# Two-input Vector instructions rewritten as scalar_tensor_tensor across the preparation and first-layer blocks, with new ROUNDS boundaries

A Trainium2 kernel in raw Bass, reviewed for correctness before it was run.

## The reference

~~~python
import numpy as np
import jax
import jax.numpy as jnp
def _softmax(x, axis=-1):
    return jax.nn.softmax(x, axis=axis)
def _gelu(x):
    return jax.nn.gelu(x, approximate=True)
def _silu(x):
    return jax.nn.silu(x)
def _sigmoid(x):
    return jax.nn.sigmoid(x)
def _layernorm(x, axis=-1, eps=1e-05):
    m = jnp.mean(x, axis=axis, keepdims=True)
    v = jnp.var(x, axis=axis, keepdims=True)
    return (x - m) / jnp.sqrt(v + eps)
def _scatter_add(tgt, idx, src, axis=0):
    return tgt.at[idx].add(src)
def _segment_sum(src, seg, n):
    return jax.ops.segment_sum(src, seg, n)
kernel_name = 'mk_gnn_ffn_d1_gnn_r16_f12fc8'
def setup_inputs(seed: int=0):
    np.random.seed(seed)
    _w = jnp.asarray
    def _rec_inputs():
        import jax
        import jax.numpy as jnp
        _gk = jax.random.key(seed)
        x = -0.0003713 + 1 * jax.random.normal(jax.random.fold_in(_gk, 1), (6250, 256), jnp.float32)
        _s = jax.random.randint(jax.random.fold_in(_gk, 2), (50000,), 0, 6250, jnp.int32)
        _d = jax.random.randint(jax.random.fold_in(_gk, 3), (50000,), 0, 6250, jnp.int32)
        _loop = jnp.arange(6250, dtype=jnp.int32)
        src = jnp.concatenate([_s, _d, _loop])
        dst = jnp.concatenate([_d, _s, _loop])
        _o = jnp.argsort(dst, stable=True)
        src = src[_o]
        dst = dst[_o]
        edge_attr_4 = jax.random.uniform(jax.random.fold_in(_gk, 11), (106250, 4), jnp.float32, 0.0, 0.999999)
        return (x, src, dst, edge_attr_4)
    x, src, dst, edge_attr_4 = _rec_inputs()
    def _L0_gnn_setup():
        import jax, jax.numpy as jnp
        import numpy as np
        N_NODES = 3125
        N_EDGES = 20000
        HIDDEN = 256
        N_LAYERS = 5
        BN_EPS = 1e-05
        def _mpnn(x, edge_index, edge_attr, mlp_w, mlp_b, ew1, ew2, bn_g, bn_b):
            n = x.shape[0]
            row, col = (edge_index[0], edge_index[1])
            deg = jax.ops.segment_sum(jnp.ones((edge_index.shape[1],), x.dtype), col, num_segments=n)
            dinv = jnp.where(deg > 0, deg ** (-0.5), 0.0)
            norm = dinv[row] * dinv[col]
            h = x
            for l in range(N_LAYERS):
                edge_fea = jnp.concatenate([edge_attr[:, 3:] @ ew1[l], edge_attr[:, 0:3] @ ew2[l]], axis=-1)
                msg = norm[:, None] * (h[row] + edge_fea)
                agg = jax.ops.segment_sum(msg, col, num_segments=n)
                h = jax.nn.relu(jnp.concatenate([h, agg], axis=1) @ mlp_w[l] + mlp_b[l])
                mu = h.mean(axis=0)
                var = h.var(axis=0)
                h = (h - mu) * jax.lax.rsqrt(var + BN_EPS) * bn_g[l] + bn_b[l]
                if l != N_LAYERS - 1:
                    h = jax.nn.relu(h)
            return h
        key = jax.random.key(seed)
        ks = jax.random.split(key, 8)
        x = jax.random.normal(ks[0], (N_NODES, HIDDEN), dtype=jnp.float32)
        edge_index = jax.random.randint(ks[1], (2, N_EDGES), 0, N_NODES, dtype=jnp.int64)
        edge_attr = jax.random.uniform(ks[2], (N_EDGES, 4), dtype=jnp.float32)
        mlp_w = jax.random.normal(ks[3], (N_LAYERS, 2 * HIDDEN, HIDDEN), dtype=jnp.float32) * (1.0 / np.sqrt(2 * HIDDEN))
        mlp_b = jnp.zeros((N_LAYERS, HIDDEN), dtype=jnp.float32)
        ew1 = jax.random.normal(ks[4], (N_LAYERS, 1, HIDDEN // 2), dtype=jnp.float32)
        ew2 = jax.random.normal(ks[5], (N_LAYERS, 3, HIDDEN // 2), dtype=jnp.float32) * (1.0 / np.sqrt(3.0))
        bn_g = jnp.ones((N_LAYERS, HIDDEN), dtype=jnp.float32)
        bn_b = jnp.zeros((N_LAYERS, HIDDEN), dtype=jnp.float32)
        return {'x': x, 'edge_index': edge_index, 'edge_attr': edge_attr, 'mlp_w': mlp_w, 'mlp_b': mlp_b, 'ew1': ew1, 'ew2': ew2, 'bn_g': bn_g, 'bn_b': bn_b}
    _L0_gnn_all = _L0_gnn_setup()
    _L0_gnn_in = {k: v for k, v in _L0_gnn_all.items() if k in ('mlp_w', 'mlp_b', 'ew1', 'ew2', 'bn_g', 'bn_b')}
    del _L0_gnn_all
    def _L0_ffn_setup():
        import jax, jax.numpy as jnp
        import numpy as np
        B, S, D, F, E, K = (8, 128, 256, 1024, 8, 2)
        key = jax.random.key(seed)
        ks = jax.random.split(key, 10)
        s = 0.02
        return {'x': jax.random.normal(ks[0], (B, S, D), dtype=jnp.float32), 'Wr': jax.random.normal(ks[1], (D, E), dtype=jnp.float32) * s, 'W1s': jax.random.normal(ks[2], (D, F), dtype=jnp.float32) * s, 'b1s': jnp.zeros((F,), dtype=jnp.float32), 'W2s': jax.random.normal(ks[3], (F, D), dtype=jnp.float32) * s, 'b2s': jnp.zeros((D,), dtype=jnp.float32), 'W1p': jax.random.normal(ks[4], (E, D, F), dtype=jnp.float32) * s, 'b1p': jnp.zeros((E, F), dtype=jnp.float32), 'W2p': jax.random.normal(ks[5], (E, F, D), dtype=jnp.float32) * s, 'b2p': jnp.zeros((E, D), dtype=jnp.float32)}
    _L0_ffn_all = _L0_ffn_setup()
    _L0_ffn_in = {k: v for k, v in _L0_ffn_all.items() if k in ('Wr', 'W1s', 'b1s', 'W2s', 'b2s', 'W1p', 'b1p', 'W2p', 'b2p')}
    del _L0_ffn_all
    return {'x': x, 'src': src, 'dst': dst, 'edge_attr_4': edge_attr_4, 'L0_gnn_mlp_w': _L0_gnn_in['mlp_w'], 'L0_gnn_mlp_b': _L0_gnn_in['mlp_b'], 'L0_gnn_ew1': _L0_gnn_in['ew1'], 'L0_gnn_ew2': _L0_gnn_in['ew2'], 'L0_gnn_bn_g': _L0_gnn_in['bn_g'], 'L0_gnn_bn_b': _L0_gnn_in['bn_b'], 'L0_ffn_Wr': _L0_ffn_in['Wr'], 'L0_ffn_W1s': _L0_ffn_in['W1s'], 'L0_ffn_b1s': _L0_ffn_in['b1s'], 'L0_ffn_W2s': _L0_ffn_in['W2s'], 'L0_ffn_b2s': _L0_ffn_in['b2s'], 'L0_ffn_W1p': _L0_ffn_in['W1p'], 'L0_ffn_b1p': _L0_ffn_in['b1p'], 'L0_ffn_W2p': _L0_ffn_in['W2p'], 'L0_ffn_b2p': _L0_ffn_in['b2p']}
def reference(x, src, dst, edge_attr_4, L0_gnn_mlp_w, L0_gnn_mlp_b, L0_gnn_ew1, L0_gnn_ew2, L0_gnn_bn_g, L0_gnn_bn_b, L0_ffn_Wr, L0_ffn_W1s, L0_ffn_b1s, L0_ffn_W2s, L0_ffn_b2s, L0_ffn_W1p, L0_ffn_b1p, L0_ffn_W2p, L0_ffn_b2p):
    import jax
    import jax.numpy as jnp
    def _L0_gnn_ref(x, edge_index, edge_attr, mlp_w, mlp_b, ew1, ew2, bn_g, bn_b):
        import jax, jax.numpy as jnp
        import numpy as np
        N_NODES = 3125
        N_EDGES = 20000
        HIDDEN = 256
        N_LAYERS = 5
        BN_EPS = 1e-05
        def _mpnn(x, edge_index, edge_attr, mlp_w, mlp_b, ew1, ew2, bn_g, bn_b):
            n = x.shape[0]
            row, col = (edge_index[0], edge_index[1])
            deg = jax.ops.segment_sum(jnp.ones((edge_index.shape[1],), x.dtype), col, num_segments=n)
            dinv = jnp.where(deg > 0, deg ** (-0.5), 0.0)
            norm = dinv[row] * dinv[col]
            h = x
            for l in range(N_LAYERS):
                edge_fea = jnp.concatenate([edge_attr[:, 3:] @ ew1[l], edge_attr[:, 0:3] @ ew2[l]], axis=-1)
                msg = norm[:, None] * (h[row] + edge_fea)
                agg = jax.ops.segment_sum(msg, col, num_segments=n)
                h = jax.nn.relu(jnp.concatenate([h, agg], axis=1) @ mlp_w[l] + mlp_b[l])
                mu = h.mean(axis=0)
                var = h.var(axis=0)
                h = (h - mu) * jax.lax.rsqrt(var + BN_EPS) * bn_g[l] + bn_b[l]
                if l != N_LAYERS - 1:
                    h = jax.nn.relu(h)
            return h
        return _mpnn(x, edge_index, edge_attr, mlp_w, mlp_b, ew1, ew2, bn_g, bn_b)
    def _L0_ffn_ref(x, Wr, W1s, b1s, W2s, b2s, W1p, b1p, W2p, b2p):
        import jax, jax.numpy as jnp
        import numpy as np
        B, S, D, F, E, K = (8, 128, 256, 1024, 8, 2)
        gelu = lambda t: jax.nn.gelu(t, approximate=False)
        shared = gelu(x @ W1s + b1s) @ W2s + b2s
        rw = jax.nn.softmax(x @ Wr, axis=-1)
        topw, topi = jax.lax.top_k(rw, K)
        topw = topw / jnp.sum(topw, axis=-1, keepdims=True)
        mask = jnp.sum(jax.nn.one_hot(topi, E, dtype=topw.dtype) * topw[..., None], axis=-2)
        h = gelu(jnp.einsum('bsd,edf->bsef', x, W1p) + b1p)
        priv = jnp.einsum('bsef,efd->bsed', h, W2p) + b2p
        routed = jnp.einsum('bsed,bse->bsd', priv, mask)
        return shared + routed
    edge_index = jnp.stack([src, dst])
    x = x + _L0_gnn_ref(_layernorm(x, axis=-1), edge_index, edge_attr_4, L0_gnn_mlp_w, L0_gnn_mlp_b, L0_gnn_ew1, L0_gnn_ew2, L0_gnn_bn_g, L0_gnn_bn_b)
    x = x + _L0_ffn_ref(_layernorm(x, axis=-1)[None], L0_ffn_Wr, L0_ffn_W1s, L0_ffn_b1s, L0_ffn_W2s, L0_ffn_b2s, L0_ffn_W1p, L0_ffn_b1p, L0_ffn_W2p, L0_ffn_b2p)[0]
    return x
_drawn_inputs = setup_inputs
def setup_inputs(seed=0):
    import zlib
    import numpy as np
    out = dict(_drawn_inputs(seed))
    spreads = {'L0_gnn_mlp_b': (0.0, 0.1),
     'L0_gnn_bn_g': (1.0, 0.2),
     'L0_gnn_bn_b': (0.0, 0.1),
     'L0_ffn_b1s': (0.0, 0.358),
     'L0_ffn_b2s': (0.0, 0.1),
     'L0_ffn_b1p': (0.0, 0.474),
     'L0_ffn_b2p': (0.0, 0.1)}
    factors = {}
    for name, (base, spread) in spreads.items():
        noise = np.random.default_rng([zlib.crc32(name.encode()), seed]).standard_normal(out[name].shape)
        drawn = base * np.exp(spread * noise) if base else spread * noise
        out[name] = jnp.asarray(drawn.astype(out[name].dtype))
    for name, factor in factors.items():
        out[name] = (out[name] * factor).astype(out[name].dtype)
    return out
~~~

## The kernel before

This version passed the check below.

Parts that the change does not touch are left out, as marked.

~~~python
from contextlib import ExitStack
import concourse.bass as bass
from concourse import mybir
F32 = mybir.dt.float32
BF16 = mybir.dt.bfloat16
I32 = mybir.dt.int32
ALU = mybir.AluOpType
ACT = mybir.ActivationFunctionType
AX_X = mybir.AxisListType.X
ds = bass.ds
P = 128
K = 4
GG = 4
R = 4
PARTS = 3
MINS = 1
EPS = 1e-5
FAR = 1000000
WIN = 20
LAGS = 4
def build(nc, x, src, dst, attr, mlp_w, mlp_b, ew1, ew2, bn_g, bn_b,
          wr, w1s, b1s, w2s, b2s, w1p, b1p, w2p, b2p, out):
    N, D = x.shape
    E = src.shape[0]
    L = mlp_w.shape[0]
    X = wr.shape[1]
    F = w1s.shape[1]
    A = attr.shape[1]
    KD = D // P
    KF = F // P
    NT = -(-N // P)
    LAST = N - (NT - 1) * P
    NP = NT * P
    NC = -(-E // P)
    CB = -(-NC // P)
    COLS = CB * P
    FULLC = E // P
    REST = E - FULLC * P
    MAXG = -(-NC // K) + GG + 1
    HW = PARTS * D
    W0 = HW + 2
    AP3 = PARTS * A
    TB = 2
    TOK = TB * P
    EACH = -(-N // TOK)
    MAXB = 2 * N // TOK + X
    NTR = NT // 3
    NU = NTR + 1
    CELLS = P * NT * P
    ROOM = CELLS + P
    LOOK = LAGS * WIN
    WIN_MAX = (E - (P - 1) * WIN - LOOK) // P
    ROUNDS = (7, 10, WIN)
    assert NT % 3 == 1 and NTR % 4 == 0 and WIN_MAX > 0
    assert KD == 2 and NC + K * (MINS + GG + 2) < COLS and REST > 0 and L >= 3
    assert (NT - 1) % 4 == 0 and NT * X <= 512
    rows0 = nc.dram_tensor("rows0", (NP, W0 // 2), I32).ap()
    rows = nc.dram_tensor("rows", (NP, HW), BF16).ap()
    attr_rows = nc.dram_tensor("attr_rows", (P, COLS * A), F32).ap()
    dense = nc.dram_tensor("dense", (NTR * ROOM, 1), BF16).ap()
    expert_in = nc.dram_tensor("expert_in", ((MAXB + 1) * TOK, D), F32).ap()
    expert_out = nc.dram_tensor("expert_out", (MAXB * TOK, D), F32).ap()
    with ExitStack() as ctx:
        def sb(name, shape, dt=F32):
            return ctx.enter_context(nc.sbuf_tensor(name, shape, dt))
        def sem(name):
            return ctx.enter_context(nc.semaphore(name))
        bank = ctx.enter_context(nc.psum_tensor("bank", [P, 8, 512], F32))
        feat_t = sb("feat_t", [P, KD, NP])
        resid = sb("resid", [P, NT, D])
        ident = sb("ident", [P, P])
        iota_row = sb("iota_row", [P, P])
        dinv = sb("dinv", [P, NT])
        zero = sb("zero", [P, 512], BF16)
# ... lines 75 to 82 left out
        attr_col = arena[:, 2 * COLS:(2 + A) * COLS].rearrange("p (c a) -> p c a", a=A)
        iota_bf = arena[:, (2 + A) * COLS:(2 + A) * COLS + P // 2].bitcast(BF16)
        SET = KD * F + KF * D
        sets = sb("sets", [P, 3 * SET + 1024])
# ... lines 87 to 89 left out
        times = sets[:, 3 * SET + 2 * NTR * WIN:3 * SET + 2 * NTR * WIN + NTR * WIN // 2].bitcast(BF16)\
            .rearrange("p (i j) -> p i j", j=WIN)
        high_parts = resid[:, :, :].rearrange("p t d -> p (t d)").bitcast(BF16).rearrange("p (t d) -> p t d", d=2 * D)
        def w1_set(s):
            return sets[:, s * SET:s * SET + KD * F].rearrange("p (k f) -> p k f", k=KD)
# ... lines 95 to 107 left out
        hi_i = dst_int.rearrange("p b e -> p (b e)")
        lo_b = stage(COLS // 2).bitcast(BF16)
        hi_b = stage(COLS // 2).bitcast(BF16)
        hi_half = stage(COLS)
        low_parts = sets[:, 0:NT * D // 2].bitcast(BF16).rearrange("p (t d) -> p t d", d=D)
# ... lines 113 to 135 left out
        CG = 8
        RADIX = NT + 1
# ... lines 138 to 145 left out
        WS = NTR * LOOK
        def look(n):
            return feat_t[:, 1, n * WS:(n + 1) * WS].rearrange("p (i j) -> p i j", j=LOOK)
        ROOM_W = ROOM // P
# ... lines 150 to 158 left out
        PAIRS = NTR * LAGS * WIN * (WIN - 1) // 2
# ... lines 160 to 201 left out
        HALF = NT // 14 * 7 + 7
# ... lines 203 to 235 left out
        TURNS = list(turns())
# ... lines 237 to 242 left out
        def place_edges(dve, i):
# ... lines 244 to 246 left out
            to = {"dst": dst_col[:, col], "src": src_col[:, col], "attr": attr_col[:, col, a]}[what]
            dve.tensor_copy(to, bank[:, i % 4, 0:P]).then_inc(placed, 1)
        def loop(engine, n, body):
            body(0)
# ... lines 251 to 307 left out
        COUNT_STEPS = -(-NC // (2 * CG))
        assert COUNT_STEPS >= NT
        with nc.Block() as block:
# ... lines 311 to 328 left out
            def _(pool):
# ... lines 330 to 334 left out
                pool.iota(iota_row[:], [[1, P]], 0, 0, **imp).then_inc(consts, 1)
                pool.iota(iota_bf, [[1, P]], 0, 0, **imp).then_inc(consts, 1)
                pool.iota(tile_at, [[P, NT]], 0, 0, **imp).then_inc(consts, 1)
                pool.iota(tile_at_end, [[P, NT]], P, 0, **imp).then_inc(consts, 1)
# ... lines 339 to 359 left out
            def _(dve):
                n = [0]
                def link(ins):
                    n[0] += 1
                    ins.then_inc(prep_v, 1)
                    dve.wait_ge(prep_v, n[0])
                dve.memset(dst_int, FAR).then_inc(padded, 1)
# ... lines 367 to 410 left out
                dve.tensor_scalar(src_hi, src_w, 7, None, ALU.arith_shift_right)
                link(dve.tensor_tensor(off_w, dst_w, triples(neg_base[:], 2).unsqueeze(2).to_broadcast([P, NTR, LOOK]),
                                       ALU.add))
                link(dve.scalar_tensor_tensor(cell, src_lo, float(NT * P), off_w, ALU.mult, ALU.add))
                link(dve.scalar_tensor_tensor(cell, src_hi, float(P), cell, ALU.mult, ALU.add))
                link(dve.tensor_scalar(valid, off_w, 0.0, None, ALU.is_ge))
                link(dve.scalar_tensor_tensor(valid, off_w, float(P), valid, ALU.is_lt, ALU.mult))
                link(dve.scalar_tensor_tensor(cell, cell, trash[:], valid, ALU.subtract, ALU.mult))
                link(dve.tensor_scalar(cell, cell, trash[:], None, ALU.add))
                link(dve.tensor_tensor(clash, cell[:, :, here], cell[:, :, 2 * WIN:3 * WIN], ALU.is_equal))
                link(dve.tensor_tensor(same, dst_w[:, :, here], dst_w[:, :, 3 * WIN:4 * WIN], ALU.is_equal))
                link(dve.tensor_tensor(clash, clash, same, ALU.add))
                link(dve.tensor_tensor(clash, clash, valid[:, :, here], ALU.mult))
                link(dve.tensor_tensor(same, dst_w[:, :, here], dst_w[:, :, WIN + 1:2 * WIN + 1], ALU.is_gt))
                link(dve.tensor_tensor(clash, clash, same, ALU.add))
                link(dve.tensor_reduce(clashes[:], clash, AX_X, ALU.add))
                dve.tensor_copy(clashes_b[:], clashes[:]).then_inc(clash_ready, 1)
                for j in range(1, WIN):
                    last = dve.tensor_tensor(equal_of(j).rearrange("p i (d j) -> p i d j", j=j),
                                             cell[:, :, :].rearrange("p i (d j) -> p i d j", j=WIN)[:, :, :, 0:j],
                                             cell[:, :, WIN + j:WIN + j + 1].unsqueeze(3).to_broadcast([P, NTR, LAGS, j]),
                                             ALU.is_equal)
                link(last)
                dve.memset(same[:, :, 0], 0.0)
# ... lines 435 to 440 left out
                link(dve.tensor_tensor(light[:], light[:], fits[:], ALU.mult))
                link(dve.scalar_tensor_tensor(same, cell[:, :, here], trash[:],
                                              light[:].unsqueeze(2).to_broadcast([P, NTR, WIN]), ALU.subtract, ALU.mult))
                dve.tensor_scalar(scatter_at, same, trash[:], None, ALU.add).then_inc(scatter_ready, 1)
                dve.wait_ge(x_in[1], 32)
                tile_stats(dve, HALF, NT, prep_v)
                n[0] += NT - HALF
                dve.wait_ge(prep_v, n[0])
                for t in range(NT):
                    last = dve.bn_aggr(ln_mv[:, t, :], ln_stats[:, t, :])
                link(last)
                dve.tensor_scalar(ln_std[:], ln_mv[:, :, 1], EPS, None, ALU.add).then_inc(root_in, 1)
                dve.wait_ge(root_out, 1)
                link(dve.reciprocal(ln_rstd[:], ln_std[:]))
                dve.scalar_tensor_tensor(ln_shift[:], ln_mv[:, :, 0], -1.0, ln_rstd[:], ALU.mult, ALU.mult)\
                    .then_inc(ln_ready, 1)
                for q in range(4):
                    dve.wait_ge(dense_zero[q], 16 * 4)
                dve.sem_inc(first_norm.placed, 2)
                def count(t, s):
                    for h in range(2):
                        dve.wait_ge(counted, 2 * t + h + 1)
                        dve.tensor_tensor(hot_lo[h], iota_bf.unsqueeze(1).to_broadcast([P, CG, P]),
                                          lo_b[:, ds(t * (2 * CG) + h * CG, CG)].unsqueeze(2).to_broadcast([P, CG, P]),
                                          ALU.is_equal).then_inc(hot_ready, 1)
                    dve.tensor_tensor(hot_hi[:, :, 0:NT], iota_bf[:, 0:NT].unsqueeze(1).to_broadcast([P, CG, NT]),
                                      hi_b[:, ds(t * (2 * CG) + CG, CG)].unsqueeze(2).to_broadcast([P, CG, NT]),
                                      ALU.is_equal).then_inc(hot_ready, 1)
                    if not isinstance(t, int) or t < NT:
                        first_norm.place(dve, t, s)
                tile_pairs(dve, count, COUNT_STEPS - NT)
                dve.wait_ge(counted, 2 * COUNT_STEPS + 3)
                link(dve.tensor_copy(deg_steps, bank[:, 4, 0:RADIX]))
                link(dve.tensor_tensor(deg1, deg_steps[:, 0:NT], deg_steps[:, 1:RADIX], ALU.subtract))
                link(dve.scalar_tensor_tensor(deg, deg1, 0.5, bank[:, 7, 0:NT], ALU.mult, ALU.add))
                dve.tensor_scalar(deg_some, deg, 0.0, None, ALU.is_gt)
                dve.tensor_scalar(deg1, deg, 1.0, None, ALU.max).then_inc(root_in, 1)
                dve.wait_ge(root_out, 2)
                link(dve.reciprocal(deg_inv, deg_root))
                link(dve.tensor_tensor(dinv[:], deg_inv, deg_some, ALU.mult))
                dve.tensor_tensor(row0_scale, ln_rstd[:], dinv[:], ALU.mult)
                dve.tensor_tensor(row0_shift, ln_shift[:], dinv[:], ALU.mult)
            @block.scalar
            def _(act):
                act.wait_ge(starts_ready, 1)
                for i in range(NTR):
                    at = act.value_load(starts_i[0:1, i:i + 1], min_val=P, max_val=WIN_MAX * P)
                    for flat, into in ((dst, dst_w), (src, src_w)):
                        from_here = flat[ds(at - WIN, (P - 1) * WIN + LOOK)]
# ... lines 490 to 496 left out
                def count(t, s):
# ... lines 498 to 500 left out
                    gated(act)
                    for c in range(CG):
                        last = act.activation(step_hi[:, c, 0:RADIX], iota_row[:, 0:RADIX], ACT.Sign,
                                              bias=hi_half[:, ds(t * (2 * CG) + c, 1)], scale=-1.0)
                    last.then_inc(step_ready, 1)
                tile_pairs(act, count, COUNT_STEPS - NT)
# ... lines 507 to 509 left out
            def _(pe):
# ... lines 511 to 522 left out
                def count(t, s):
                    if not isinstance(t, int) or t < NT:
                        first_norm.turn(pe, t, s)
                    for h in range(2):
                        pe.wait_ge(hot_ready, 3 * t + 2 * h + 1)
                        if h == 0:
                            pe.wait_ge(step_ready, t + 1)
# ... lines 530 to 547 left out
        row0_mid = sem("row0_mid")
        row0_lo = sem("row0_lo")
        row0_stored = sem("row0_stored")
        attr_stored = sem("attr_stored")
# ... lines 552 to 561 left out
        NR0 = -(-NT // 4)
        row0_f = row_out
        high_words = resid[:, :, :].bitcast(I32)
        low_words = sets[:, 0:NT * D // 2].bitcast(I32).rearrange("p (t d) -> p t d", d=D // 2)
        with nc.Block() as block:
            @block.sync
            def _(sp):
# ... lines 569 to 572 left out
                with nc.allow_non_contiguous_dma(reason="one word a row"):
                    sp.dma_start(rows0[:, HW // 2:W0 // 2].rearrange("(t p) a -> p t a", p=P),
                                 dinv[:].bitcast(I32).unsqueeze(2)).then_inc(row0_stored, 16)
                for i in range(NR0):
                    nt = min(4, NT - i * 4)
                    sp.wait_ge(row0_lo, i + 1)
                    to = rows0[i * 4 * P:(i * 4 + nt) * P, :].rearrange("(t p) d -> p t d", p=P)
                    sp.dma_start(to[:, :, 0:D], high_words[:, i * 4:i * 4 + nt, :]).then_inc(row0_stored, 16)
                    sp.dma_start(to[:, :, D:HW // 2], low_words[:, i * 4:i * 4 + nt, :]).then_inc(row0_stored, 16)
                sp.wait_ge(placed, len(TURNS))
                sp.dma_start(attr_rows, arena[:, 2 * COLS:(2 + A) * COLS]).then_inc(attr_stored, 16)
                sp.wait_ge(params_in, 48)
                sp.wait_ge(row0_stored, 16 * (2 * NR0 + 1))
                sp.wait_ge(attr_stored, 16)
            @block.vector
            def _(dve):
                def link(ins):
                    plan_links[0] += 1
                    ins.then_inc(plan_v, 1)
                    dve.wait_ge(plan_v, plan_links[0])
                def whole(i):
                    if i >= 2:
                        dve.wait_ge(row0_lo, i - 1)
                        dve.wait_ge(row0_mid, i - 1)
                    for u in range(min(4, NT - i * 4)):
                        t = i * 4 + u
                        last = dve.tensor_scalar(row0_f[:, i % 2, u, :], resid[:, t, :], row0_scale[:, t:t + 1],
                                                 row0_shift[:, t:t + 1], ALU.mult, ALU.add)
                    last.then_inc(row0_v, 1)
                def rest(i):
                    nt = min(4, NT - i * 4)
                    dve.wait_ge(row0_v, i + 1)
                    dve.wait_ge(row0_hi, i + 1)
                    dve.tensor_tensor(row0_f[:, i % 2, 0:nt, :], row0_f[:, i % 2, 0:nt, :],
                                      high_parts[:, i * 4:i * 4 + nt, 0:D], ALU.subtract).then_inc(row0_rest, 1)
                def low(i):
                    nt = min(4, NT - i * 4)
                    dve.wait_ge(row0_mid, i + 1)
                    dve.tensor_tensor(low_parts[:, i * 4:i * 4 + nt, :], row0_f[:, i % 2, 0:nt, :],
                                      high_parts[:, i * 4:i * 4 + nt, D:2 * D], ALU.subtract).then_inc(row0_lo, 1)
                whole(0)
                rest(0)
                for i in range(1, NR0):
                    whole(i)
                    rest(i)
                    low(i - 1)
                low(NR0 - 1)
                dve.memset(edge_w[:], 0.0).then_inc(edge_w_zero, 1)
                dve.memset(edge_sum_t[:], 0.0).then_inc(edge_w_zero, 1)
                dve.memset(edge_mix[:], 0.0).then_inc(edge_w_zero, 1)
                for i in range(2 * CB, len(TURNS)):
                    place_edges(dve, i)
                shift = K.bit_length() - 1
                def groups(into, last, first):
                    w = into.shape[1]
                    link(dve.scalar_tensor_tensor(span[:, 0:w], last, float(K), first, ALU.add, ALU.subtract))
                    link(dve.tensor_copy(span_i[:, 0:w], span[:, 0:w]))
                    link(dve.tensor_scalar(span_i[:, 0:w], span_i[:, 0:w], shift, None, ALU.arith_shift_right))
                    link(dve.tensor_copy(into, span_i[:, 0:w]))
                def heads(ap):
                    return ap[:, 0:NT:3]
# ... lines 634 to 646 left out
                chosen(base_b[:], triples(neg_base[:], 1), follows)
                link(dve.tensor_tensor(base_m[:], triples(neg_base[:], 2), triples(neg_base[:], 1), ALU.subtract))
                link(dve.tensor_tensor(base_m[:], base_m[:], heavy, ALU.mult))
                link(dve.tensor_tensor(base_m[:], base_m[:], triples(neg_base[:], 1), ALU.add))
                groups(n_2, triples(last_c, 1), start_2)
                link(dve.tensor_tensor(n_2, n_2, light[:], ALU.subtract))
                link(dve.tensor_scalar(n_2, n_2, -1.0, 1.0, ALU.add, ALU.max))
                link(dve.scalar_tensor_tensor(start_3, n_2, float(K), start_2, ALU.mult, ALU.add))
                link(dve.tensor_scalar(start_3, start_3, float(K), None, ALU.add))
                link(dve.tensor_tensor(start_3, start_3, triples(first_z, 2), ALU.subtract))
                link(dve.tensor_tensor(start_3, start_3, light[:], ALU.mult))
                link(dve.tensor_tensor(start_3, start_3, triples(first_z, 2), ALU.add))
# ... lines 659 to 676 left out
            def _(act):
# ... lines 678 to 682 left out
                def middle(i):
                    nt = min(4, NT - i * 4)
                    act.wait_ge(row0_rest, i + 1)
                    act.activation(high_parts[:, i * 4:i * 4 + nt, D:2 * D], row0_f[:, i % 2, 0:nt, :], ACT.Copy)\
                        .then_inc(row0_mid, 1)
# ... lines 688 to 705 left out
        GW = W0 + AP3 + 2
        assert NT * D // 2 == graph(NT * D // 2).shape[1]
        GOT0 = R * K * GW // 2
        GOT = R * K * HW // 2
# ... lines 710 to 721 left out
        DENSE_PARTS = (0, 12, 24, 34, NT)
        EARLY = DENSE_PARTS[1]
        MIX = (3, 6)
        ROW_BANKS = (4, 5, 6, 3)
# ... lines 726 to 732 left out
        MIX_AT = (2 + A) * COLS + P // 2
# ... lines 734 to 743 left out
        BT = 4
        NB = NT // BT + 1
        NPAIR = NT // 2 + 1
        WA = D + AP3
# ... lines 748 to 754 left out
        EW = NTR * WIN
        LG = 4
        NL = WIN // LG
        HALF_W = WIN // 2
# ... lines 759 to 842 left out
        MAX_ALL = L * NT * MAXG
        FILL = 8 * P
        slots_zero = sem("slots_zero")
        with nc.Block() as block:
            @block.sync
            def _(sp):
# ... lines 849 to 859 left out
                def layer(l, first, final):
# ... lines 861 to 881 left out
                    for i in range(NB - 1):
# ... lines 883 to 885 left out
                        to = rows[i * BT * P:(i * BT + nt) * P, :].rearrange("(t p) d -> p t d", p=P)
                        sp.dma_start(to[:, :, 0:2 * D], high_parts[:, i * BT:i * BT + nt, :]).then_inc(rows_stored[i % 4], 16)
                        sp.dma_start(to[:, :, 2 * D:HW], low_parts[:, i * BT:i * BT + nt, :]).then_inc(rows_stored[i % 4], 16)
                sp.sem_inc(landed, R)
                load(0)
# ... lines 891 to 896 left out
                for rows_of, count in fill:
                    for a in range(0, count, FILL):
                        u = min(FILL, count - a) // P
                        sp.dma_start(rows_of[a:a + u * P, :].rearrange("(p u) d -> p u d", u=u),
                                     zero[:].bitcast(F32).unsqueeze(1).to_broadcast([P, u, D])).then_inc(slots_zero, 16)
                        n += 1
                        sp.wait_ge(slots_zero, 16 * n)
# ... lines 904 to 940 left out
            def _(act):
# ... lines 942 to 1060 left out
                act.dma_start(dense_in_sb[:, 0:EARLY * P], dense_cells(0, 0, EARLY)).then_inc(dense_early, 16)
                act.dma_start(attr_got[:, 0:K, :].rearrange("p j a -> p (j a)"), attr_rows[:, 0:K * A])\
                    .then_inc(attr_in_ring, 16)
                in_layers(act, layer)
                act.wait_ge(dense_early, 16 * (L * NTR + 1))
            @block.vector
            def _(dve):
# ... lines 1068 to 1071 left out
                CHAIN = 4
                def layer(l, first, final):
# ... lines 1074 to 1085 left out
                    def ones(base, base_2=None):
                        now = dve.snap(g, min_val=0, max_val=MAX_ALL)
                        c = dve.snap(col, min_val=0, max_val=COLS - K)
                        at = now % R * K
                        dve.wait_ge(group_done, now + 1)
                        gated(dve)
                        dst_here = dst_col[:, ds(c, K)].unsqueeze(2).to_broadcast([P, K, P])
                        lanes = (iota_bf if first else bank[:, 7, 0:P]).unsqueeze(1).to_broadcast([P, K, P])
                        ins = dve.scalar_tensor_tensor(hot[:, ds(at, K), :], lanes, base, dst_here, ALU.subtract, ALU.is_equal)
                        if base_2 is not None:
                            ins = dve.scalar_tensor_tensor(hot_2[:, ds(at, K), :], lanes, base_2, dst_here,
                                                           ALU.subtract, ALU.is_equal)
                        if first:
                            dve.wait_ge(landed, now + (R + 1))
                            gated(dve)
                            dve.wait_ge(attr_in_ring, now * 16 + 32)
                            gated(dve)
                            here = got0[:, ds(at, K), :]
                            def attr_part(n):
                                return here[:, :, W0 + n * A:W0 + n * A + A]
                            def made(n):
                                dve.wait_ge(attr_v, now * 4 + n)
                                gated(dve)
                            def scaled(to):
                                return dve.tensor_tensor(to, attr_got[:, ds(at, K), :],
                                                         here[:, :, HW:W0].bitcast(F32).to_broadcast([P, K, A]), ALU.mult)
                            scaled(attr_rest[:, 0, :, :]).then_inc(attr_v, 1)
                            scaled(attr_part(0)).then_inc(attr_v, 1)
                            made(2)
                            for to in (attr_rest[:, 1, :, :], attr_part(1)):
                                dve.tensor_tensor(to, attr_rest[:, 0, :, :], attr_part(0), ALU.subtract).then_inc(attr_v, 1)
                            made(4)
                            ins = dve.tensor_tensor(attr_part(2), attr_rest[:, 1, :, :], attr_part(1), ALU.subtract)
                        ins.then_inc(hot_in, 1)
                        dve.reg_add(g, g, 1)
                        dve.reg_add(col, col, K)
                    def start_h(i, what):
                        c = dve.value_load(plan_h[:, ds(i + (what + 1) * NU, 1)], min_val=0, max_val=COLS)
                        dve.reg_mov(col, c)
                        return dve.value_load(plan_h[:, ds(i + what * NU, 1)], min_val=1, max_val=MAXG)
                    def take(t, b):
                        q = l * NT + t
                        dve.wait_ge(sum_done, q + 1)
                        dve.wait_ge(sum_turned, q + 1)
                        gated(dve)
                        if first:
                            edges = bank[:, 7, 0:AP3] if b == 0 else bank[:, 4, 0:AP3] if b == 1 else bank[:, 4, AP3:2 * AP3]
                            for to in (summed[:, D:WA], tile(edge_sum, t)):
                                if b == 5:
                                    dve.scalar_tensor_tensor(to, edges, dinv[:, ds(t, 1)], tile(edge_sum, t), ALU.mult, ALU.add)
                                else:
                                    dve.tensor_scalar(to, edges, dinv[:, ds(t, 1)], None, ALU.mult)
                        else:
                            dve.tensor_copy(summed[:, D:WA], tile(edge_sum, t))
# ... lines 1140 to 1186 left out
                    links = [0]
                    def link(ins):
                        links[0] += 1
                        ins.then_inc(stats_v, 1)
                        dve.wait_ge(stats_v, l * CHAIN + links[0])
                    link(stats_h(NTR, LAST, 1))
# ... lines 1193 to 1202 left out
                    dve.wait_ge(coeffs2, l + 1)
                    dve.tensor_tensor(bn_shift[:], tile(layer_s, l), bn_prod[:], ALU.subtract).then_inc(coeffs, 1)
                    def turned_pair(p, w):
                        dve.wait_ge(row_turned, l * NPAIR + p + 1)
                        gated(dve)
                        return bank[:, ROW_BANKS[p % 4], 0:w * D].rearrange("p (t d) -> p t d", t=w)
                    def rest(p):
# ... lines 1210 to 1215 left out
                        for u in range(w):
                            t = p * 2 + u
                            last = dve.scalar_tensor_tensor(row_rest[:, p % 4, u, :], here[:, u, :], dinv[:, t:t + 1],
                                                            high_parts[:, t, 0:D], ALU.mult, ALU.subtract)
                        last.then_inc(row_taken, 1)
                    def low(p):
                        w = min(2, NT - p * 2)
                        dve.wait_ge(rows_mid, l * NPAIR + p + 1)
                        gated(dve)
                        dve.tensor_tensor(low_parts[:, p * 2:p * 2 + w, :], row_rest[:, p % 4, 0:w, :],
                                          high_parts[:, p * 2:p * 2 + w, D:2 * D], ALU.subtract).then_inc(rows_lo, 1)
                    def add_final(p):
                        w = min(2, NT - p * 2)
                        if p * 2 + w > HALF:
                            dve.wait_ge(x_back[1], 32)
                        else:
                            dve.wait_ge(x_back[0], 16)
                        here = resid[:, p * 2:p * 2 + w, :]
                        dve.tensor_tensor(here, turned_pair(p, w), here, ALU.add).then_inc(row_taken, 1)
                    def final_stats(p):
                        dve.wait_ge(row_taken, l * NPAIR + p + 5)
# ... lines 1237 to 1251 left out
                m = [plan_links[0]]
                def chain(ins):
                    m[0] += 1
                    ins.then_inc(plan_v, 1)
                    dve.wait_ge(plan_v, m[0])
                def over(ap, n, w):
                    return ap.unsqueeze(n).to_broadcast(w)
                chain(dve.tensor_copy(dinv_p[:, 0, :], dinv[:]))
                chain(dve.tensor_tensor(dinv_r, dinv[:], dinv_p[:, 0, :], ALU.subtract))
                chain(dve.tensor_copy(dinv_p[:, 1, :], dinv_r))
                dve.tensor_tensor(dinv_p[:, 2, :], dinv_r, dinv_p[:, 1, :], ALU.subtract)
                dve.tensor_copy(ident_b, ident[:])
                dve.tensor_scalar(lane, trash[:], -1.0, float(CELLS), ALU.mult, ALU.add)
                dve.wait_ge(edge_win, 16 * 3 * NTR)
                dve.tensor_scalar(edge_hi_i, edge_src, 7, None, ALU.arith_shift_right)
                chain(dve.tensor_tensor(edge_off, edge_dst, over(triples(neg_base[:], 2), 2, [P, NTR, WIN]), ALU.add))
                chain(dve.tensor_scalar(edge_src, edge_src, P - 1, None, ALU.bitwise_and))
                chain(dve.tensor_copy(edge_lo, edge_src.rearrange("p i j -> p (i j)")))
                dve.sem_inc(edge_set, 1)
                dve.tensor_copy(edge_hi, edge_hi_i)
                chain(dve.tensor_scalar(edge_off, edge_off, -1.0, float(P), ALU.max, ALU.min))
                chain(dve.scalar_tensor_tensor(edge_off, edge_off, 1.0, over(light[:], 2, [P, NTR, WIN]), ALU.add, ALU.mult))
                chain(dve.tensor_scalar(edge_at, edge_off, -1.0, None, ALU.add))
                def pick(i):
                    chain(dve.tensor_tensor(hi_hot, over(iota_bf[:, 0:NT], 1, [P, WIN, NT]),
                                            over(edge_hi[:, i, :], 2, [P, WIN, NT]), ALU.is_equal))
                    dve.wait_ge(spread_used, (i + 1) * NL)
                    for h in range(2):
                        part = slice(h * HALF_W, (h + 1) * HALF_W)
                        dve.tensor_tensor(picked_e[:, part, :], look_bank(i, h).rearrange("p (j h) -> p j h", h=NT),
                                          hi_hot[:, part, :], ALU.mult).then_inc(picked_v, 1)
                    dve.wait_ge(picked_v, 2 * i + 2)
                    chain(dve.tensor_reduce(scale_e, picked_e, AX_X, ALU.add))
                    chain(dve.tensor_tensor(attr_e[:, 0, :, :], edge_attr[:, i, :, :], over(scale_e, 2, [P, WIN, A]), ALU.mult))
                    if i:
                        dve.wait_ge(edge_summed, i)
                    chain(dve.tensor_copy(attr_p[:, :, 0:A], attr_e[:, 0, :, :]))
                    chain(dve.tensor_tensor(attr_e[:, 1, :, :], attr_e[:, 0, :, :], attr_p[:, :, 0:A], ALU.subtract))
                    chain(dve.tensor_copy(attr_p[:, :, A:2 * A], attr_e[:, 1, :, :]))
                    dve.tensor_tensor(attr_p[:, :, 2 * A:AP3], attr_e[:, 1, :, :], attr_p[:, :, A:2 * A], ALU.subtract)
                    dve.tensor_tensor(edge_hot, over(iota_bf, 1, [P, WIN, P]), over(edge_at[:, i, :], 2, [P, WIN, P]),
                                      ALU.is_equal).then_inc(edge_parts_in, 1)
                for i in range(NTR):
                    pick(i)
                dve.wait_ge(edge_summed, NTR + 1)
                dve.tensor_tensor(edge_sum[:, 2:3 * NTR:3, :],
                                  bank[:, 5, 0:NTR * AP3].rearrange("p (i a) -> p i a", a=AP3),
                                  over(triples(dinv[:], 2), 2, [P, NTR, AP3]), ALU.mult).then_inc(edge_parts_in, 1)
                dve.sem_inc(row_taken, 4)
                dve.sem_inc(rows_lo, 4)
                dve.sem_inc(sum_placed, 1)
                in_layers(dve, layer)
            @block.tensor
            def _(pe):
                turns_h = pe.alloc_register("pe_turns")
                hot_at = pe.alloc_register("pe_hot_at")
                got_at = pe.alloc_register("pe_got_at")
                slot = pe.alloc_register("pe_slot")
                pe.reg_mov(turns_h, 1)
                pe.reg_mov(hot_at, 0)
                pe.reg_mov(got_at, 0)
                pe.reg_mov(slot, 0)
                def layer(l, first, final):
                    def zeroed(b):
                        pe.matmul(bank[:, b, 0:2 * D], zero[:, 0:P], zero[:, 0:2 * D], start=True, stop=False)
                    def group(b, edges, shared=False):
                        pe.wait_ge(hot_in if first else landed, pe.snap(turns_h, min_val=1, max_val=MAX_ALL + R + 1))
                        gated(pe)
                        at = pe.snap(hot_at, min_val=0, max_val=(R - 1) * K * P)
                        from_here = pe.snap(got_at, min_val=0, max_val=(R - 1) * K * (GW if first else HW))
                        rows_here, wide = (got0_flat, GW) if first else (got_flat, HW)
                        def add(b, edges, ones, j, start, stop):
                            to = tile(bank, b)
                            pe.matmul(to, ones, rows_here[:, ds(from_here + j * wide, 2 * D)], start=start, stop=False)
                            mm = pe.matmul(to[:, D:2 * D], ones, rows_here[:, ds(from_here + (j * wide + 2 * D), D)],
                                           start=False, stop=stop)
                            if first:
                                mm = pe.matmul(edges, ones, rows_here[:, ds(from_here + (j * wide + W0), AP3)], start=False,
                                               stop=stop)
                            return mm
# ... lines 1332 to 1344 left out
                        else:
                            pe.reg_add(hot_at, hot_at, K * P)
                            pe.reg_alu(hot_at, hot_at, R * K * P - 1, ALU.bitwise_and)
                            pe.reg_alu(got_at, hot_at, HW // P, ALU.mult)
                    def edges_zero(e, w):
                        if first:
# ... lines 1351 to 1500 left out
                def sum_edges(i):
                    pe.wait_ge(edge_parts_in, i + 1)
                    for j in range(WIN):
                        mm = pe.matmul(bank[:, 5, i * AP3:(i + 1) * AP3], edge_hot[:, j, :], attr_p[:, j, :], start=False,
# ... lines 1505 to 1515 left out
                sum_edges(NTR - 1)
                pe.wait_ge(edge_parts_in, NTR + 1)
                pe.sem_inc(group_done, R)
                pe.sem_inc(sum_turned, 1)
# ... lines 1520 to 1546 left out
        with nc.Block() as block:
# ... lines 1548 to 1596 left out
            def _(pe):
# ... lines 1598 to 1602 left out
                LAG = 2
# ... lines 1604 to 1686 left out
        NS = NT // TB
        NS1 = NS // 2 + 2
        FT = 5
        NF = NS - NS1
# ... lines 1691 to 1707 left out
        with nc.Block() as block:
# ... lines 1709 to 1736 left out
            def _(dve):
                n = [0]
                def link(ins):
                    n[0] += 1
                    ins.then_inc(route_v, 1)
                    dve.wait_ge(route_v, n[0])
                dve.sem_inc(shared.sums_taken, 1)
                dve.wait_ge(route_c, 4)
                link(dve.tensor_copy(logit, bank[:, 7, 0:NT * X].rearrange("p (t e) -> p t e", e=X)))
                link(dve.tensor_reduce(most, logit, AX_X, ALU.max))
                dve.tensor_tensor(prob2, logit, over_experts(most), ALU.subtract).then_inc(shifted, 1)
                dve.tensor_scalar(real, node_no, float(N), None, ALU.is_lt)
                dve.wait_ge(powers, 1)
# ... lines 1750 to 2034 left out
_INS = ['x', 'src', 'dst', 'edge_attr_4', 'L0_gnn_mlp_w', 'L0_gnn_mlp_b', 'L0_gnn_ew1', 'L0_gnn_ew2',
        'L0_gnn_bn_g', 'L0_gnn_bn_b', 'L0_ffn_Wr', 'L0_ffn_W1s', 'L0_ffn_b1s', 'L0_ffn_W2s', 'L0_ffn_b2s',
        'L0_ffn_W1p', 'L0_ffn_b1p', 'L0_ffn_W2p', 'L0_ffn_b2p']
_OUTS = [((6250, 256), 'float32')]
def kernel(**inputs):
# ... lines 2040 to 2045 left out
    for name in _INS:
        a = _np.ascontiguousarray(inputs[name])
        arrays[f"in_{name}_dram"] = a
        args.append(nc.dram_tensor(f"in_{name}_dram", a.shape, _mybir.dt.from_np(a.dtype), kind="ExternalInput").ap())
    for i, (shape, dtype) in enumerate(_OUTS):
        dt = _mybir.dt.from_np(_np.dtype(dtype))
        args.append(nc.dram_tensor(f"out_{i}_dram", shape, dt, kind="ExternalOutput").ap())
# ... lines 2053 to 2057 left out
~~~

## The change

Several Vector-engine compares, subtracts and products with two SBUF inputs are issued as `scalar_tensor_tensor` with a neutral scalar: add 0.0 before `is_equal`, multiply by 1.0 before `subtract` or `mult`. The results should stay bit for bit the same, while the Vector engine should get in the way of GpSimd's descriptor work less. With GpSimd freer, `ROUNDS` moves from (7, 10, WIN) to (9, 12, WIN), so that more of the dense-matrix scatter is done early and less is left for the last part.

~~~diff
--- before.py
+++ after.py
@@ -49,9 +49,9 @@
     CELLS = P * NT * P
     ROOM = CELLS + P
     LOOK = LAGS * WIN
     WIN_MAX = (E - (P - 1) * WIN - LOOK) // P
-    ROUNDS = (7, 10, WIN)
+    ROUNDS = (9, 12, WIN)
     assert NT % 3 == 1 and NTR % 4 == 0 and WIN_MAX > 0
     assert KD == 2 and NC + K * (MINS + GG + 2) < COLS and REST > 0 and L >= 3
     assert (NT - 1) % 4 == 0 and NT * X <= 512
     rows0 = nc.dram_tensor("rows0", (NP, W0 // 2), I32).ap()
@@ -459,14 +459,16 @@
                 dve.sem_inc(first_norm.placed, 2)
                 def count(t, s):
                     for h in range(2):
                         dve.wait_ge(counted, 2 * t + h + 1)
-                        dve.tensor_tensor(hot_lo[h], iota_bf.unsqueeze(1).to_broadcast([P, CG, P]),
-                                          lo_b[:, ds(t * (2 * CG) + h * CG, CG)].unsqueeze(2).to_broadcast([P, CG, P]),
-                                          ALU.is_equal).then_inc(hot_ready, 1)
-                    dve.tensor_tensor(hot_hi[:, :, 0:NT], iota_bf[:, 0:NT].unsqueeze(1).to_broadcast([P, CG, NT]),
-                                      hi_b[:, ds(t * (2 * CG) + CG, CG)].unsqueeze(2).to_broadcast([P, CG, NT]),
-                                      ALU.is_equal).then_inc(hot_ready, 1)
+                        dve.scalar_tensor_tensor(hot_lo[h], iota_bf.unsqueeze(1).to_broadcast([P, CG, P]), 0.0,
+                                                 lo_b[:, ds(t * (2 * CG) + h * CG, CG)].unsqueeze(2)
+                                                 .to_broadcast([P, CG, P]),
+                                                 ALU.add, ALU.is_equal).then_inc(hot_ready, 1)
+                    dve.scalar_tensor_tensor(hot_hi[:, :, 0:NT], iota_bf[:, 0:NT].unsqueeze(1).to_broadcast([P, CG, NT]), 0.0,
+                                             hi_b[:, ds(t * (2 * CG) + CG, CG)].unsqueeze(2)
+                                             .to_broadcast([P, CG, NT]),
+                                             ALU.add, ALU.is_equal).then_inc(hot_ready, 1)
                     if not isinstance(t, int) or t < NT:
                         first_norm.place(dve, t, s)
                 tile_pairs(dve, count, COUNT_STEPS - NT)
                 dve.wait_ge(counted, 2 * COUNT_STEPS + 3)
@@ -602,15 +604,17 @@
                 def rest(i):
                     nt = min(4, NT - i * 4)
                     dve.wait_ge(row0_v, i + 1)
                     dve.wait_ge(row0_hi, i + 1)
-                    dve.tensor_tensor(row0_f[:, i % 2, 0:nt, :], row0_f[:, i % 2, 0:nt, :],
-                                      high_parts[:, i * 4:i * 4 + nt, 0:D], ALU.subtract).then_inc(row0_rest, 1)
+                    dve.scalar_tensor_tensor(row0_f[:, i % 2, 0:nt, :], row0_f[:, i % 2, 0:nt, :], 1.0,
+                                             high_parts[:, i * 4:i * 4 + nt, 0:D], ALU.mult, ALU.subtract)\
+                        .then_inc(row0_rest, 1)
                 def low(i):
                     nt = min(4, NT - i * 4)
                     dve.wait_ge(row0_mid, i + 1)
-                    dve.tensor_tensor(low_parts[:, i * 4:i * 4 + nt, :], row0_f[:, i % 2, 0:nt, :],
-                                      high_parts[:, i * 4:i * 4 + nt, D:2 * D], ALU.subtract).then_inc(row0_lo, 1)
+                    dve.scalar_tensor_tensor(low_parts[:, i * 4:i * 4 + nt, :], row0_f[:, i % 2, 0:nt, :], 1.0,
+                                             high_parts[:, i * 4:i * 4 + nt, D:2 * D], ALU.mult, ALU.subtract)\
+                        .then_inc(row0_lo, 1)
                 whole(0)
                 rest(0)
                 for i in range(1, NR0):
                     whole(i)
@@ -1106,17 +1110,20 @@
                             def made(n):
                                 dve.wait_ge(attr_v, now * 4 + n)
                                 gated(dve)
                             def scaled(to):
-                                return dve.tensor_tensor(to, attr_got[:, ds(at, K), :],
-                                                         here[:, :, HW:W0].bitcast(F32).to_broadcast([P, K, A]), ALU.mult)
+                                return dve.scalar_tensor_tensor(to, attr_got[:, ds(at, K), :], 1.0,
+                                                                here[:, :, HW:W0].bitcast(F32).to_broadcast([P, K, A]),
+                                                                ALU.mult, ALU.mult)
                             scaled(attr_rest[:, 0, :, :]).then_inc(attr_v, 1)
                             scaled(attr_part(0)).then_inc(attr_v, 1)
                             made(2)
                             for to in (attr_rest[:, 1, :, :], attr_part(1)):
-                                dve.tensor_tensor(to, attr_rest[:, 0, :, :], attr_part(0), ALU.subtract).then_inc(attr_v, 1)
+                                dve.scalar_tensor_tensor(to, attr_rest[:, 0, :, :], 1.0, attr_part(0), ALU.mult, ALU.subtract)\
+                                    .then_inc(attr_v, 1)
                             made(4)
-                            ins = dve.tensor_tensor(attr_part(2), attr_rest[:, 1, :, :], attr_part(1), ALU.subtract)
+                            ins = dve.scalar_tensor_tensor(attr_part(2), attr_rest[:, 1, :, :], 1.0, attr_part(1),
+                                                           ALU.mult, ALU.subtract)
                         ins.then_inc(hot_in, 1)
                         dve.reg_add(g, g, 1)
                         dve.reg_add(col, col, K)
                     def start_h(i, what):
@@ -1272,10 +1279,10 @@
                 chain(dve.tensor_scalar(edge_off, edge_off, -1.0, float(P), ALU.max, ALU.min))
                 chain(dve.scalar_tensor_tensor(edge_off, edge_off, 1.0, over(light[:], 2, [P, NTR, WIN]), ALU.add, ALU.mult))
                 chain(dve.tensor_scalar(edge_at, edge_off, -1.0, None, ALU.add))
                 def pick(i):
-                    chain(dve.tensor_tensor(hi_hot, over(iota_bf[:, 0:NT], 1, [P, WIN, NT]),
-                                            over(edge_hi[:, i, :], 2, [P, WIN, NT]), ALU.is_equal))
+                    chain(dve.scalar_tensor_tensor(hi_hot, over(iota_bf[:, 0:NT], 1, [P, WIN, NT]), 0.0,
+                                                   over(edge_hi[:, i, :], 2, [P, WIN, NT]), ALU.add, ALU.is_equal))
                     dve.wait_ge(spread_used, (i + 1) * NL)
                     for h in range(2):
                         part = slice(h * HALF_W, (h + 1) * HALF_W)
                         dve.tensor_tensor(picked_e[:, part, :], look_bank(i, h).rearrange("p (j h) -> p j h", h=NT),
@@ -1288,10 +1295,11 @@
                     chain(dve.tensor_copy(attr_p[:, :, 0:A], attr_e[:, 0, :, :]))
                     chain(dve.tensor_tensor(attr_e[:, 1, :, :], attr_e[:, 0, :, :], attr_p[:, :, 0:A], ALU.subtract))
                     chain(dve.tensor_copy(attr_p[:, :, A:2 * A], attr_e[:, 1, :, :]))
                     dve.tensor_tensor(attr_p[:, :, 2 * A:AP3], attr_e[:, 1, :, :], attr_p[:, :, A:2 * A], ALU.subtract)
-                    dve.tensor_tensor(edge_hot, over(iota_bf, 1, [P, WIN, P]), over(edge_at[:, i, :], 2, [P, WIN, P]),
-                                      ALU.is_equal).then_inc(edge_parts_in, 1)
+                    dve.scalar_tensor_tensor(edge_hot, over(iota_bf, 1, [P, WIN, P]), 0.0,
+                                             over(edge_at[:, i, :], 2, [P, WIN, P]), ALU.add, ALU.is_equal)\
+                        .then_inc(edge_parts_in, 1)
                 for i in range(NTR):
                     pick(i)
                 dve.wait_ge(edge_summed, NTR + 1)
                 dve.tensor_tensor(edge_sum[:, 2:3 * NTR:3, :],
~~~

## The check

The check is the build for the chip, then a run in the instruction-level simulator with its race detector on. The run must end, and the outputs must be finite and agree with the reference within bounds. The ways it can end:

A. it passes
B. a data race: two accesses to the same memory (SBUF, PSUM or DRAM) that nothing orders, a PSUM bank conflict among them
C. a semaphore race: a wait that different increments can meet, or an increment or clear that is not ordered with a wait and can change what the wait sees
D. deadlock or hang: instructions wait on each other for ever, whether the build finds the cycle, the simulator stops, or the run times out
E. NaN or inf turns up in an output or on the way
F. wrong values: finite, but they differ from the reference by more than the check allows
G. a read of memory that was never written or still holds another tile's data, or an access out of bounds
H. the build refuses the kernel: no space, an operand or instruction that the hardware rules do not allow, or a check of the builder such as low-precision accumulation
I. the chip stops the program with an error

## The review, before the run

**ROUNDS.** This is the place that deserves the least trust, because its uses are not shown. The visible code suggests what it does. `cell` column `WIN + j` is compared with columns `0:j` of four neighbouring windows, giving a count in `times`. Columns are then scattered into `dense` in order, so a later column overwrites an earlier one with a larger count.

`ROUNDS` appears to cut the 20 columns into three consecutive parts. The parts were 7, 3 and 10 columns and become 9, 3 and 8. The total is still WIN, so any wait for the complete scatter keeps its value. Each boundary moves by two, so the parity of starts and lengths is kept if two sets of anything alternate. Only a literal 7 or 10 in the omitted code would break.

The scatter inputs are safe from the move. `scatter_at` is finished before `scatter_ready`, ahead of the count loop. `times` starts at `3 * SET + 640`, or word 12928 of `sets`. `low_parts` covers words 0 to 6271, so row splitting does not overwrite it. Moving columns earlier shortens the time these buffers must live.

**Operand order.** The existing line `dve.scalar_tensor_tensor(span[:, 0:w], last, float(K), first, ALU.add, ALU.subtract)` fixes the meaning as (in0 op0 scalar) op1 in1. Each rewritten subtraction keeps its minuend as in0: `row0_f`, `attr_rest[:, 0]` or `attr_rest[:, 1]`. No sign is reversed.

**Numerics.** The Vector engine computes in fp32 internally, as the Trainium skill's "VectorE: DVE Perf Modes" states. Adding 0.0 to small integer lanes and multiplying by 1.0 are exact. The compare and the subtraction see the same values as before, and the output rounds once. The first `scaled` output is still the full product and the second its narrower copy, so the three-part attribute split is unchanged.

**Shapes and dtypes.** All rewritten operands have a partition and two free dimensions: `[P, CG, P]`, `[P, CG, NT]`, `[P, nt, D]`, `[P, K, A]`, `[P, WIN, NT]` and `[P, WIN, P]`. The passing version already issues this form with two free dimensions, a broadcast input and a `ds(...)` offset, as in `hot[:, ds(at, K), :]`. The compare with three free dimensions through `equal_of(j)` remains `tensor_tensor`. Mixed fp32 and bf16 inputs already occur in `row_rest` with `high_parts`. Immediate scalars are also already used. A builder restriction on narrow subtraction output remains possible but unlikely.

**Semaphores.** The increments carry over one for one. `count` still gives three `hot_ready` per step, matching PE's `3 * t + 2 * h + 1`. `rest` and `low` give one `row0_rest` and one `row0_lo` per i. `ones` still gives four `attr_v` per group, two from `scaled` and two from the loop, matching `now * 4 + n` with n of 2 and 4. The last `ins` still carries `hot_in`. `pick` keeps its chained increment on `hi_hot` and one `edge_parts_in` on `edge_hot`.

**Ordering and reuse.** `hot_lo[h]` and `hot_hi` are rewritten behind `counted`. In `rest`, in0 and out are the same `row0_f` slice, elementwise at identical addresses, behind `row0_v` and `row0_hi`. Reuse of the two `row0_f` slots still waits for `row0_lo` and `row0_mid` at `i - 1`. `attr_p` and `edge_hot` keep the `edge_summed` wait. No access loses a semaphore.

**PSUM and unwritten memory.** None of the rewritten operands is in PSUM. `picked_e`, which reads `look_bank`, is untouched. The read and write extents are identical, so no new unwritten bytes are read.

**Timing.** Vector instructions may run longer and Pool starts two more columns earlier. Neither adds a dependency, so no new wait cycle is visible.

Chances: A 88%, B 3%, C 2%, D 1%, E 0.5%, F 2%, G 0.5%, H 2.5%, I 0.5%.

Forecast: A

## The result

The version passed the check. It also gave the right result on a Trainium2 chip.

## Which parts matter

Each of these was run through the same check:

- the change without its part at lines 463 to 468 (from `dve.tensor_tensor(hot_lo[h], iota_bf.unsqueeze(1).to_broadcast([P, CG,`) of the kernel before: passed the check
- the change without its part at lines 606 to 612 (from `dve.tensor_tensor(row0_f[:, i % 2, 0:nt, :], row0_f[:, i % 2, 0:nt, :]`) of the kernel before: passed the check
- the change without its part at lines 1116 to 1118 (from `dve.tensor_tensor(to, attr_rest[:, 0, :, :], attr_part(0), ALU.subtrac`) of the kernel before: passed the check

## Why

The change swaps instruction forms at nine places and moves two entries of `ROUNDS`. Each swap keeps its operands, output slice and semaphore increment. For the swaps, the pass therefore rests on equal arithmetic and on unchanged counts.

**Arithmetic.** The operand order is (in0 op0 scalar) op1 in1. The untouched line `link(dve.scalar_tensor_tensor(span[:, 0:w], last, float(K), first, ALU.add, ALU.subtract))` uses it that way. In each rewritten subtraction the minuend stays in0 and is multiplied by 1.0. The compares add 0.0 to an iota of lane numbers. The products become attr times 1.0 times the row weight. The Vector engine computes in fp32 internally (the Trainium skill, "VectorE: DVE Perf Modes"), and none of these extra steps changes a value. A neutral scalar of 0.0 beside `ALU.mult` would have zeroed the minuend. Swapped inputs would have turned a residual's sign.

**`hot_ready`.** Each trip of `count` gives three increments, two for `hot_lo` and one for `hot_hi`. NC is 831, so `COUNT_STEPS` is 52 and, with one trip per step (`tile_pairs` is not printed), the total is 156. The Tensor engine's highest printed wait, `3 * t + 2 * h + 1` at t = 51 and h = 1, is exactly 156. A lost increment would have left that wait unmet.

**`row0_rest` and `row0_lo`.** NR0 is 13, the last trip with one tile. `rest` and `low` each give one increment per trip, and sync's wait ends at `row0_lo, i + 1` = 13. The in-place update of `row0_f` reads and writes the same elements, after the waits on `row0_v` and `row0_hi`. Reuse of a `row0_f` slot still waits for both `row0_lo` and `row0_mid` at `i - 1`.

**`attr_v`.** The two `scaled` calls give 2 and the loop over `to` gives 2 more. These match `made(2)`, `made(4)` and the stride of 4 in `now * 4 + n`. The statement in that loop carries its `.then_inc(attr_v, 1)` on a continuation line. Without it `made(4)` would never have been satisfied. The last `ins` still carries `hot_in`.

**`edge_parts_in`.** Sixteen `pick` calls and the closing product give 17, which is the wait `NTR + 1`.

**The build.** The passing version already used immediates and two-input compares of this form, as with `hot[:, ds(at, K), :]`. The build took the new uses as well.

**Runs with a part left out.** Restoring the old compares in `count`, the old subtractions in `rest` and `low`, or the old three-part subtractions in `ones` passed in each case. No one of these three rewrites is therefore needed for another to work. No such run reverts `ROUNDS`, `scaled`, `hi_hot` or `edge_hot`. For these the only evidence from runs is that every version shown with the new form passed.

**Not settled.** How `ROUNDS` is consumed lies in lines that are not printed, so the account of three parts (7, 3, 10 becoming 9, 3, 8) remains an inference. What the evidence supports is that the new boundaries gave right values. Whether the new forms change contention with GpSimd is also open, since no timing is given. They still take two tensor inputs, and the Trainium skill, "SBUF — State Buffer", says a Vector instruction with two SBUF inputs contends with a GpSimd instruction that reads SBUF.

## On a chip

The result states that this version also gave the right result on a Trainium2 chip, so values on that chip are not left open for the run made. Nothing shown gives timings or repeated chip runs, so any speed gain and rarer orderings remain not run.

## The review in hindsight

The forecast of A was right. Two steps decided it. The operand order was fixed from an existing line with `ALU.subtract` as op1 ("fixes the meaning as (in0 op0 scalar) op1 in1"), and the increments were matched one for one, including `attr_v` against `made(2)` and `made(4)`. Precedents in the passing kernel kept the build risk low.

The count argument could have been closed harder. The totals 156 for `hot_ready` and 17 for `edge_parts_in` follow from printed constants, given one trip of `count` per step, and equal the highest printed waits. The review gave only the per-step match.

"None of the rewritten operands is in PSUM" was stated as a fact although several of those buffers are declared in lines that are not printed. It did not matter, because the operands are the same as in the passing version. The account of `ROUNDS` was marked as a suggestion, and no run above tests that account.

## What to carry to other kernels

When an instruction is replaced by a form with an extra neutral operand, check the operand order against an existing use, the neutral scalar against its operator, and that each increment survived the move to a continuation line. Then compute the total of increments over all trips and compare it with the highest wait. Correct values say nothing about speed: a two-input Vector instruction in SBUF still has two inputs after such a rewrite, so contention with GpSimd needs its own measurement.
